# A change to a kernel

A Trainium2 kernel in Tile. Each change is traced through the code before it is run; then its result is given, and at the end why.

## The inputs

From the reference program:

~~~python
kernel_name = 'mk_adj_resnorm_d4_adj_512_0ef04c'
~~~

The reference program's inputs, by name, type and shape:

~~~text
x: float32 [128, 64, 512]
adj: float32 [128, 64, 64]
nodemask: bool [128, 64]
L0_gnn_W1: float32 [1024, 512]
L0_gnn_b1: float32 [1024]
L0_gnn_gamma: float32 [1024]
L0_gnn_beta: float32 [1024]
L0_gnn_W2: float32 [512, 1024]
L0_gnn_b2: float32 [512]
L1_gnn_w: float32 [512, 512]
L1_gnn_a: float32 [512]
L2_gnn_W1: float32 [512, 512]
L2_gnn_b1: float32 [512]
L2_gnn_W2: float32 [512, 512]
L2_gnn_b2: float32 [512]
L2_gnn_W3: float32 [512, 512]
L2_gnn_b3: float32 [512]
L3_gnn_W_qkv: float32 [512, 1536]
L3_gnn_W_out: float32 [512, 512]
L3_gnn_b_out: float32 [512]
~~~

## The kernel

This version passes the check below. Parts that the changes do not touch are left out, as marked.

~~~python
from contextlib import ExitStack, nullcontext
import concourse.bass as bass
import concourse.tile as tile
from concourse import mybir
from concourse.masks import make_identity
from concourse._compat import with_exitstack
FP = mybir.dt.float32
U8 = mybir.dt.uint8
AF = mybir.ActivationFunctionType
ALU = mybir.AluOpType
AX = mybir.AxisListType
P = 128
C = 64
D = 512
DH = 1024
HEADS = 8
G = 4
T = G * P
KD = D // P
Q = 256
EPS = 1e-5
BIG = 3.4028234663852886e38
TINY = 1.1754943508222875e-38
LA = LD = LG = 0.33
B11, B21, B22, T1, T2, T3, T4 = range(7)
ORDER = (B11, T1, T2, B21, T3, B22, T4)
RING = 20
# ... lines 28 to 56 left out
):
    nc = tc.nc
    NT = x.shape[0]
    NPAIR = NT // P
    NGRP = NPAIR // G
    SCALE = 64 ** -0.5
    const = ctx.enter_context(tc.tile_pool(name="const", bufs=1))
    wring = ctx.enter_context(tc.tile_pool(name="wring", bufs=RING))
    xp = ctx.enter_context(tc.tile_pool(name="xp", bufs=3))
    big = ctx.enter_context(tc.tile_pool(name="big", bufs=8))
    sp = ctx.enter_context(tc.tile_pool(name="sp", bufs=3))
    work = ctx.enter_context(tc.tile_pool(name="work", bufs=7))
    grp = ctx.enter_context(tc.tile_pool(name="grp", bufs=2))
    small = ctx.enter_context(tc.tile_pool(name="small", bufs=4))
    dram = ctx.enter_context(tc.tile_pool(name="dram", bufs=1, space=bass.MemoryType.DRAM))
    ps_acc = ctx.enter_context(tc.tile_pool(name="ps_acc", bufs=4, space=bass.MemoryType.PSUM))
    ps_gt = ctx.enter_context(tc.tile_pool(name="ps_gt", bufs=4, space=bass.MemoryType.PSUM))
    ident = const.tile([P, P], FP, name="ident")
    make_identity(nc, ident)
    ones = const.tile([P, P], FP, name="ones")
    nc.vector.memset(ones, 1.0)
    eps_t = const.tile([P, 1], FP, name="eps_t")
    nc.vector.memset(eps_t, EPS)
    identc = const.tile([P, C], FP, name="identc")
    nc.vector.tensor_add(identc, ident[:, 0:C], ident[:, C:P])
    def in_turn(*engines):
        stack = ExitStack()
        for e in engines:
            before = next((i for i in reversed(nc.cur_bb.bb.instructions) if i.engine == e), None)
            if before is not None:
                stack.enter_context(tc.issue_after(before))
        return stack
    PE, DVE, ACT, POOL, SP = (
# ... lines 90 to 93 left out
        def __init__(self, engine, kind):
            self.engine, self.kind = engine, kind
        def __getattr__(self, name):
            op = getattr(self.engine, name)
            if self.kind not in strict:
                return op
            def call(*args, **kwargs):
                with in_turn(self.kind):
                    return op(*args, **kwargs)
            return call
    ten, vec, act = Engine(nc.tensor, PE), Engine(nc.vector, DVE), Engine(nc.scalar, ACT)
    def load_group(q):
        g0 = q * 2 * G
        xg = xp.tile([P, G, D], FP, name=f"x_{q}", tag="x")
        xsrc = x[q * T : (q + 1) * T, :].rearrange("(p t) d -> t p d", t=P)
        atc = grp.tile([P, G, C], FP, name=f"atc_{q}", tag="atc", bufs=3)
# ... lines 110 to 114 left out
        else:
            load_adn(g)
            wb = grp.tile([P, G, C], FP, name=f"wb_{q}", tag="wb", bufs=1)
# ... lines 118 to 127 left out
    def load_adn(g):
        g0 = g["q"] * 2 * G
        g["adn"] = grp.tile([P, G, C], FP, name=f"adn_{g['q']}", tag="adn", bufs=2)
        nc.sync.dma_start(out=g["adn"], in_=adj[g0 : g0 + 2 * G].rearrange("(p g) i e -> (g i) p e", g=2))
    def load_atx(g):
        g0 = g["q"] * 2 * G
        atx = grp.tile([P, 2, C], FP, name=f"atx_{g['q']}", tag="atx", bufs=3)
        for h in range(2):
            nc.sync.dma_start(
                out=atx[h * C : (h + 1) * C],
                in_=adjT[g0 : g0 + 2 * G].rearrange("(a z) e i -> z e a i", z=4)[1 + h],
            )
        g["atx"] = atx
    def load_masks(g):
        q = g["q"]
        mj = grp.tile([P, 2, 2, C], U8, name=f"mj_{q}", tag="mj", bufs=3)
# ... lines 144 to 148 left out
        mr = grp.tile([P, G, C], U8, name=f"mr_{q}", tag="mr", bufs=3)
# ... lines 150 to 156 left out
    def load_row(src, n, name):
        t = const.tile([P, n], FP, name=name)
        nc.gpsimd.dma_start(out=t, in_=src.partition_broadcast(P))
        return t
    def load_col(src, n, name):
        t = const.tile([P, n], FP, name=name)
        nc.gpsimd.dma_start(out=t, in_=src.rearrange("(c p) -> p c", p=P))
        return t
    b1_bc = const.tile([P, DH], FP, name="b1_bc")
    ga_col = load_col(gamma, DH // P, "ga_col")
    be_col = load_col(beta, DH // P, "be_col")
    wa_bc = const.tile([P, D], FP, name="wa_bc")
    bw_bc = const.tile([P, D], FP, name="bw_bc")
    mcol = const.tile([P, NPAIR], FP, name="mcol")
    mi = const.tile([P, NPAIR], FP, name="mi")
    mcol8 = const.tile([P, NPAIR], U8, name="mcol8")
    mi8 = const.tile([P, NPAIR], U8, name="mi8")
    def load_masks_cols():
        nc.gpsimd.dma_start(out=mcol8, in_=mask_col)
        nc.gpsimd.dma_start(out=mi8, in_=mask_i)
    class Weight:
        def __init__(self, src, col0, name, halves=1, scaled=False):
            self.src, self.col0, self.name, self.halves, self.scaled = src, col0, name, halves, scaled
            self.kept = []
        def quad_src(self, u, k, n):
            r0, c0 = (u * 2 + k) * 2 * P, self.col0 + n * Q
            return self.src[r0 : r0 + 2 * P, c0 : c0 + Q].rearrange("(c p) n -> p c n", p=P)
        def tile(self, what, q, u):
            return wring.tile([P, 2, Q], FP, name=f"{self.name}{what}_{q}_{u}", tag="wq")
        def load(self, q, what, u):
            t = self.tile(f"w{what}", q, u)
            if what < 3 and not self.scaled:
                k, n = ((0, 0), (1, 0), (1, 1))[what]
                nc.sync.dma_start(out=t, in_=self.quad_src(u, k, n))
            else:
                nc.sync.dma_start(out=t, in_=self.kept[u][what])
            return t
        def load_quads(self, q=0):
            quads = []
            for u in range(self.halves):
                b = {}
                for k, n in ((0, 0), (1, 0), (0, 1), (1, 1)):
                    b[k, n] = self.tile(f"b{k}{n}", q, u)
                    nc.sync.dma_start(out=b[k, n], in_=self.quad_src(u, k, n))
                quads.append(b)
            return quads
        def make(self, quads):
            for got in self.making(quads):
                pass
            return got
        def making(self, quads):
            got = [[None] * self.halves for _ in range(7)]
            to_keep = []
            for u, b in enumerate(quads):
                t1, t2, t3, t4 = (self.tile(f"t{n}", 0, u) for n in range(1, 5))
# ... lines 212 to 220 left out
                for what, t in (whole | made if self.scaled else made).items():
                    kept[what] = dram.tile([P, 2, Q], FP, name=f"{self.name}k{what}_{u}", tag=f"{self.name}k{what}_{u}")
# ... lines 223 to 230 left out
        def load_raw(self):
            self.raw = []
            for u in range(self.halves):
                t = big.tile([P, 4, 2, Q], FP, name=f"{self.name}r_{u}", tag="big")
                for n, (k, m) in enumerate(((0, 0), (0, 1), (1, 1), (1, 0))):
                    nc.sync.dma_start(out=t[:, n], in_=self.quad_src(u, k, m))
                self.raw.append(t)
        def scale(self):
            self.quads = []
            for u, raw in enumerate(self.raw):
                s = big.tile([P, 4, 2, Q], FP, name=f"{self.name}s_{u}", tag="big")
# ... lines 242 to 251 left out
        def beta_times(self):
            bb = sp.tile([P, DH // P, P], FP, name="bb", tag="s")
            nc.gpsimd.tensor_copy(bb, be_col.unsqueeze(2).to_broadcast([P, DH // P, P]))
            ps = ps_acc.tile([P, 2, Q], FP, name="bwps", tag="acc")
# ... lines 256 to 268 left out
    w_g = [Weight(t, 0, f"gw{'abc'[n]}") for n, t in enumerate((gW1, gW2, gW3))]
# ... lines 270 to 273 left out
    class Stream:
        def __init__(self, uses):
# ... lines 276 to 286 left out
            self.uses = uses
        def pump(self, uses=None):
            end = len(self.todo) - uses if uses else 0
            while len(self.todo) > end and self.held + self.todo[0][3] <= RING:
# ... lines 291 to 300 left out
        def make(self, wt, q):
            if q == 0 and wt in self.to_make:
                with in_turn(DVE):
                    self.here[wt, 0] = wt.make(self.to_make.pop(wt))
        def make_half(self, wt):
            with in_turn(DVE):
                if wt in self.to_make:
                    self.half = wt.making(self.to_make.pop(wt))
                    next(self.half)
                else:
                    self.here[wt, 0] = next(self.half)
        def keep(self, wt):
            wt.make(by_pairs[wt])
            self.held -= 4 * wt.halves
            self.pump()
        def used(self, wt):
            self.held -= 4 if not wt.scaled else 0
            self.pump()
        def take(self, wt, q, what):
            self.pump()
            at = self.uses.index((wt, q))
            if what == ORDER[3] and at + 1 < len(self.uses):
                self.make(*self.uses[at + 1])
            if q == 0:
                self.make(wt, q)
            if q > 0:
                return self.here.pop((wt, q, what))
            return self.here[wt, q][what]
        def done(self, wt, q, what):
            if q > 0:
                self.held -= wt.halves
            else:
                self.held -= 2 if what == ORDER[0] else 1
            self.pump()
    def load_wa():
        a_bc = work.tile([P, D], FP, name="a_bc", tag="w")
        nc.gpsimd.dma_start(out=a_bc, in_=a.partition_broadcast(P))
        wr = []
        for c in range(KD):
            t = work.tile([P, D], FP, name=f"wr_{c}", tag="w")
            nc.sync.dma_start(out=t, in_=w[c * P : (c + 1) * P, :])
            wr.append(t)
        return a_bc, wr
    def make_wa(a_bc, wr):
        wa_col = small.tile([P, KD], FP, name="wa_col", tag="wa_col", bufs=1)
        for c in range(KD):
            vec.scalar_tensor_tensor(
                wr[c], wr[c], 1.0, a_bc, ALU.mult, ALU.mult, accum_out=wa_col[:, c : c + 1]
            )
        dg = work.tile([P, KD, P], FP, name="wa_diag", tag="w")
        for c in range(KD):
            vec.tensor_scalar_mul(dg[:, c, :], ident, wa_col[:, c : c + 1])
        return dg
    def spread_wa(dg):
        ps = ps_gt.tile([P, D], FP, name="wa_ps", tag="gt")
        ten.matmul(ps, ones, dg.rearrange("p c d -> p (c d)"), start=True, stop=True)
        act.copy(wa_bc, ps)
    def bcast(t, n):
        return t.unsqueeze(2).to_broadcast([P, n, C])
    def row2(t, c0):
        return t[:, c0 : c0 + Q].unsqueeze(1).to_broadcast([P, 2, Q])
    def rstd(mv, n, key, at=slice(None)):
        rs = small.tile([P, n], FP, name=f"rs_{key}", tag="rs")
        act.activation(rs[:, at], mv[:, at, 1], AF.Sqrt, bias=eps_t)
        vec.reciprocal(rs[:, at], rs[:, at])
        return rs
    def layer_norm(xg, key, pairs=range(G), late=()):
        mv = small.tile([P, G, 2], FP, name=f"mv_{key}", tag="mv")
        for p in pairs:
            st = small.tile([P, 6], FP, name=f"st_{key}_{p}", tag="st")
            vec.bn_stats(st, xg[:, p, :])
            vec.bn_aggr(mv[:, p, :], st)
        rs = rstd(mv, G, key, slice(pairs[0], pairs[-1] + 1))
        def scale(ps):
            for p in ps:
                vec.tensor_scalar(
                    xg[:, p, :], xg[:, p, :], mv[:, p, 0:1], rs[:, p : p + 1], ALU.subtract, ALU.mult
                )
        scale(p for p in pairs if p not in late)
        return lambda: scale(late)
    def graph_T(src, mat, dst, duo, key, both=False):
        ps = [ps_gt.tile([P, 4, 2, C], FP, name=f"gt_{key}_{duo}_{g}", tag="gt") for g in range(2)]
# ... lines 383 to 399 left out
    last_add = {}
    def newest(engine):
        return next(i for i in reversed(nc.cur_bb.bb.instructions) if i.engine == engine)
    def behind(key):
        return tc.issue_after(last_add[key]) if key in last_add else nullcontext()
    class Left:
        def __init__(self, key):
            self.key = key
            self.t = big.tile([P, KD, T], FP, name=f"aT_{key}", tag="big")
        def quad(self, m, k):
            return self.t[:, 2 * k : 2 * k + 2, m * Q : (m + 1) * Q]
        def sums(self):
            s = sp.tile([P, 3, 2, Q], FP, name=f"s_{self.key}", tag="s")
            s1, s2, s4 = (s[:, n] for n in range(3))
            s3 = self.quad(1, 0)
            vec.tensor_add(s1, s3, self.quad(1, 1))
            vec.tensor_sub(s2, s1, self.quad(0, 0))
            vec.tensor_sub(s3, self.quad(0, 0), s3)
            vec.tensor_sub(s4, self.quad(0, 1), s2)
            self.left = {
                B11: self.quad(0, 0), B21: self.quad(0, 1), B22: s4, T4: self.quad(1, 1),
                T1: s1, T2: s2, T3: s3,
            }
            return self
    def product(acc, lefts, wt_q, what, first, last, flipped):
        ws = stream.take(*wt_q, what)
        n_k = 2 * len(lefts)
# ... lines 427 to 439 left out
    def multiply(lefts, wt_q, dst, key, flipped=False, res=None, stops=(3,), then=None, held={}):
        acc = [ps_acc.tile([P, 2, Q], FP, name=f"{n}_{key}", tag="acc") for n in "ab"]
        def snap(ps, m, n, what):
            t = work.tile([P, 2, Q], FP, name=f"{what}_{key}", tag="w")
            last_add[f"{key}.{what}"] = (act.copy(t, ps) if res is None else vec.tensor_add(t, ps, res(m, n))).ins
            return t
        pa, pc = acc
        product(pa, lefts, wt_q, B11, True, False, flipped)
        s1 = snap(pa, 0, 0, "u1")
        if 1 in stops:
            yield
        product(pc, lefts, wt_q, T1, True, False, flipped)
        s5 = snap(pc, 1, 1, "u5")
        if 2 in stops:
            yield
        product(pa, lefts, wt_q, T2, False, False, flipped)
        s2 = snap(pa, 0, 1, "u2")
        last_add[f"{key}.p3"] = newest(PE)
        if 3 in stops:
            yield
        pb = ps_acc.tile([P, 2, Q], FP, name=f"c_{key}", tag="acc")
        product(pb, lefts, wt_q, B21, True, True, flipped)
        with behind(held.get(4)):
            vec.tensor_add(dst(0, 0), pb, s1)
        if then:
            then(0, 0, dst(0, 0))
        if 4 in stops:
            yield
        product(pa, lefts, wt_q, T3, False, False, flipped)
        last_add[f"{key}.d"] = vec.tensor_add(dst(1, 1), pa, s5).ins
        if then:
            then(1, 1, dst(1, 1))
        last_add[f"{key}.p5"] = newest(PE)
        if 5 in stops:
            yield
        product(pc, lefts, wt_q, B22, False, True, flipped)
        last_add[f"{key}.p6"] = newest(PE)
        with behind(held.get(6)):
            last_add[key] = vec.tensor_add(dst(0, 1), pc, s2).ins
        if then:
            then(0, 1, dst(0, 1))
        if 6 in stops:
            yield
        product(pa, lefts, wt_q, T4, False, True, flipped)
        last_add[f"{key}.p7"] = newest(PE)
        if then:
            then(1, 0, pa)
        elif res is None:
            act.copy(dst(1, 0), pa)
        else:
            vec.tensor_add(dst(1, 0), pa, res(1, 0))
    def whole(gen):
        for _ in gen:
            pass
    def nat(t):
        return lambda m, n: t[:, 2 * m : 2 * m + 2, n * Q : (n + 1) * Q]
    def turned(t):
        return lambda m, n: t[:, 2 * n : 2 * n + 2, m * Q : (m + 1) * Q]
    def along(dst, src):
        n, B = src.shape[1], 32
        vec.transpose(dst, bcast(src, n))
        for g in range(2):
            for b in range(2):
                here, there = (slice(g * C + k * B, g * C + (k + 1) * B) for k in (b, 1 - b))
                done = vec.transpose(
                    dst[there, :, b * B : (b + 1) * B], src[here].unsqueeze(2).to_broadcast([B, n, B])
                )
        return done
    def prepare(g):
        q, atc = g["q"], g["atc"]
        ht = grp.tile([P, G, C], FP, name=f"ht_{q}", tag="ht", bufs=1)
        vec.tensor_scalar(ht, atc, 0.0, None, ALU.not_equal)
        db = small.tile([P, 2, G], FP, name=f"db_{q}", tag="db")
        vec.reduce_sum(db[:, 1], ht, axis=AX.X)
        hn = grp.tile([P, 2, G, C], FP, name=f"hn_{q}", tag="hn", bufs=1)
        deg = small.tile([P, G], FP, name=f"deg_{q}", tag="deg")
        rowsum = small.tile([P, G], FP, name=f"rowsum_{q}", tag="rowsum")
        def by_rows():
            vec.tensor_scalar(hn[:, 0], g["adn"], 0.0, None, ALU.not_equal)
            vec.reduce_sum(deg, hn[:, 0], axis=AX.X)
            vec.reduce_sum(rowsum, g["adn"], axis=AX.X)
        inv = small.tile([P, 2, G], FP, name=f"inv_{q}", tag="inv")
        def inverse(dst, src):
            vec.tensor_scalar_max(dst, src, TINY)
            vec.reciprocal(dst, dst)
            vec.scalar_tensor_tensor(dst, src, 0.0, dst, ALU.is_gt, ALU.mult)
# ... lines 526 to 535 left out
        cs = small.tile([P, G], FP, name=f"cs_{q}", tag="cs")
        g["cs"], g["rowsum"] = cs, rowsum
        if q > 0:
            if q > 2:
                yield
            rb = grp.tile([P, G, C], FP, name=f"rb_{q}", tag="rb", bufs=1)
            with behind(f"wo_{q - 3}.d"):
                along(rb, inv[:, 0])
        hb = grp.tile([P, G, C], FP, name=f"hb_{q}", tag="hb", bufs=1)
        vec.tensor_mul(hb, ht, bcast(inv[:, 1], G))
        yield
        sm = grp.tile([P, G, C], FP, name=f"smat_{q}", tag="smat", bufs=2)
        s_ps = [ps_gt.tile([P, G, C], FP, name=f"sps_{q}_{h}", tag="gt") for h in range(2)]
# ... lines 549 to 559 left out
        if q == 0:
            yield
            d_ps = [ps_gt.tile([P, G], FP, name=f"dps_{q}_{h}", tag="gt") for h in range(2)]
# ... lines 563 to 577 left out
    def prepare_masks(g):
        q = g["q"]
        mj, mr = g["mj"], g["mr"]
        neg = grp.tile([P, 2, 2, C], FP, name=f"neg_{q}", tag="neg", bufs=1)
# ... lines 582 to 586 left out
        m2 = grp.tile([P, G, C], FP, name=f"m2_{q}", tag="m2", bufs=1)
# ... lines 588 to 593 left out
        g["neg"] = neg
    def shifted(g, key):
        with behind(key):
            for p in range(G):
                vec.tensor_add(g["x"][:, p, :], g["x"][:, p, :], gb3_bc)
            prepare_masks(g)
    def first_half(g):
        q, xg = g["q"], g["x"]
        pair = lambda p: xg[:, p, :]
        left = Left(f"l0_{q}")
        for duo in range(2):
# ... lines 605 to 607 left out
        h = [big.tile([P, 2, DH], FP, name=f"h_{q}_{m}", tag="big") for m in range(2)]
        for n in range(2):
# ... lines 610 to 618 left out
            if n == 0:
                st = small.tile([P, G, 2, 6], FP, name=f"sth_{q}", tag="sth", bufs=2)
# ... lines 621 to 634 left out
        for m in range(2):
            mv = small.tile([P, 2, 2], FP, name=f"mvh_{q}_{m}", tag="mvh")
# ... lines 637 to 645 left out
        for duo in range(2):
# ... lines 647 to 658 left out
        for left in lefts:
# ... lines 660 to 666 left out
        s4 = small.tile([P, G], FP, name=f"s4_{q}", tag="s4")
        for p in range(G):
            prod = work.tile([P, D], FP, name=f"xwa_{q}_{p}", tag="w")
# ... lines 670 to 672 left out
        e = grp.tile([P, G, C], FP, name=f"e_{q}", tag="e", bufs=1)
        along(e, s4)
        t = grp.tile([P, G, C], FP, name=f"t_{q}", tag="t", bufs=1)
# ... lines 676 to 681 left out
        tn = grp.tile([P, G, C], FP, name=f"tn_{q}", tag="tn", bufs=1)
# ... lines 683 to 685 left out
        den = small.tile([P, G], FP, name=f"den_{q}", tag="den")
        vec.reduce_sum(den, tn, axis=AX.X)
        vec.reciprocal(den, den)
        rd = grp.tile([P, G, C], FP, name=f"rd_{q}", tag="rd", bufs=1)
# ... lines 690 to 692 left out
        left = Left(f"l1_{q}")
        for duo in range(2):
# ... lines 695 to 699 left out
        last_add[f"l1s_{q}"] = next(
            i for i in reversed(nc.cur_bb.bb.instructions) if i.engine == DVE
        )
        y = big.tile([P, G, D], FP, name=f"y_{q}", tag="big")
        for _ in multiply([left], (w_l1, q), nat(y), f"l1w_{q}", stops=(5,)):
            yield "p1"
        for p in range(G):
            vec.scalar_tensor_tensor(
                xg[:, p, :], y[:, p, :], g["rowsum"][:, p : p + 1], xg[:, p, :], ALU.mult, ALU.add
            )
        rest = layer_norm(xg, f"l1_{q}", late=(2, 3))
# ... lines 711 to 714 left out
    def row_ratio(g, tn, at):
        n = tn.shape[1]
        ratio = small.tile([P, n], FP, name=f"ratio_{g['q']}_{at.start}", tag="ratio")
        vec.reduce_sum(ratio, tn, axis=AX.X)
        vec.reciprocal(ratio, ratio)
        vec.tensor_mul(ratio, ratio, g["rowsum"][:, at])
        return ratio
    def doubled(g):
        for p in range(G):
            vec.scalar_tensor_tensor(
                g["x"][:, p, :], g["x"][:, p, :], 2.0, b2_bc, ALU.mult, ALU.add
            )
    def constant(g):
        for p in range(G):
            vec.scalar_tensor_tensor(
                g["x"][:, p, :], bw_bc, g["cs"][:, p : p + 1], g["x"][:, p, :], ALU.mult, ALU.add
            )
    def rows_of(p, ts, quads, u0=0, u1=None, ps=None, ns=range(2)):
        if ps is None:
            ps = ps_acc.tile([P, 2, Q], FP, name=f"pp_{p}", tag="acc")
        us = range(len(ts))[u0:u1]
        for n in ns:
            for u in us:
                for c in range(KD):
                    ten.matmul(
                        ps[:, n, :], ts[u][:, c, p * P : (p + 1) * P], quads[u][c // 2, n][:, c % 2],
                        start=(n == 0 and u == 0 and c == 0), stop=(u == len(ts) - 1 and c == KD - 1),
                        skip_group_check=True,
                    )
        return ps
    def first_group(g):
        q, xg = g["q"], g["x"]
        pair = lambda p: xg[:, p, :]
        def stats(mv, st, at, src):
            vec.bn_stats(st, src)
            vec.bn_aggr(mv[:, at, :], st)
        def normed(dst, mv, rs, at):
            vec.tensor_scalar(dst, dst, mv[:, at, 0:1], rs[:, at : at + 1], ALU.subtract, ALU.mult)
        def root(mv, key):
            rs = small.tile([P, 2], FP, name=f"rs_{key}", tag="rs")
            act.activation(rs, mv[:, :, 1], AF.Sqrt, bias=eps_t)
            return rs
        left = Left("l0_0")
        for duo in range(2):
# ... lines 759 to 761 left out
        h = [big.tile([P, 2, DH], FP, name=f"h_0_{m}", tag="big") for m in range(2)]
        sth = small.tile([P, G, 2, 6], FP, name="sth_0", tag="sth", bufs=2)
        def hidden(p, n):
            ps = ps0 if p == n == 0 else rows_of(p, [left.t], by_pairs[w_1[n]])
            hp = h[p // 2][:, p % 2, n * D : (n + 1) * D]
            vec.scalar_tensor_tensor(
                hp, ps.rearrange("p n f -> p (n f)"), g["inv"][:, 0, p : p + 1], b1_bc[:, n * D : (n + 1) * D],
                ALU.mult, ALU.add,
            )
            act.activation(hp, hp, AF.Relu)
        def h_stats(p, n):
            vec.bn_stats(sth[:, p, n, :], h[p // 2][:, p % 2, n * D : (n + 1) * D])
        for p in range(G):
            hidden(p, 0)
# ... lines 776 to 780 left out
        for m in range(2):
            mv = small.tile([P, 2, 2], FP, name=f"mvh_0_{m}", tag="mvh")
# ... lines 783 to 798 left out
        for duo in range(2):
# ... lines 800 to 805 left out
        s4 = small.tile([P, G], FP, name="s4_0", tag="s4")
        e = grp.tile([P, G, C], FP, name="e_0", tag="e", bufs=1)
        t = grp.tile([P, G, C], FP, name="t_0", tag="t", bufs=1)
        tn = grp.tile([P, G, C], FP, name="tn_0", tag="tn", bufs=1)
        ratios = {}
        mvs = [small.tile([P, 2, 2], FP, name=f"mv_l0_0_{d}", tag="mvp") for d in range(2)]
        def out_of_2(p, ps):
            vec.scalar_tensor_tensor(
                pair(p), ps.rearrange("p n f -> p (n f)"), g["inv"][:, 0, p : p + 1], pair(p), ALU.mult, ALU.add
            )
            st = small.tile([P, 6], FP, name=f"st_l0_0_{p}", tag="st")
            stats(mvs[p // 2], st, p % 2, pair(p))
        def scored(d):
            rs = root(mvs[d], f"l0_0_{d}")
            vec.reciprocal(rs, rs)
            for p in range(2 * d, 2 * d + 2):
                normed(pair(p), mvs[d], rs, p % 2)
            for p in range(2 * d, 2 * d + 2):
                prod = work.tile([P, D], FP, name=f"xwa_0_{p}", tag="w")
                vec.scalar_tensor_tensor(
                    prod, pair(p), 1.0, wa_bc, ALU.mult, ALU.mult, accum_out=s4[:, p : p + 1]
                )
            at = slice(2 * d, 2 * d + 2)
            along(e[:, at], s4[:, at])
        def attention(d):
            at = slice(2 * d, 2 * d + 2)
            vec.tensor_add(t[:, at], e[:, at], bcast(s4[:, at], 2))
            act.activation(t[:, at], t[:, at], AF.Tanh, scale=0.125)
            vec.scalar_tensor_tensor(t[:, at], t[:, at], 0.1, t[:, at], ALU.mult, ALU.max)
            act.activation(t[:, at], t[:, at], AF.Exp, scale=8.0)
            vec.tensor_mul(tn[:, at], t[:, at], g["adn"][:, at])
            vec.tensor_mul(t[:, at], t[:, at], g["atc"][:, at])
            ratios[d] = row_ratio(g, tn[:, at], at)
# ... lines 839 to 845 left out
        ps = rows_of(2, hts, w2)
# ... lines 847 to 850 left out
        ps = rows_of(3, hts, w2, 0, 1)
# ... lines 852 to 855 left out
        left = Left("l1_0")
# ... lines 857 to 860 left out
        mvs = [small.tile([P, 2, 2], FP, name=f"mv_l1_0_{d}", tag="mvp") for d in range(2)]
        def out_of_l1(p):
            ps = rows_of(p, [left.t], by_pairs[w_l1])
            vec.scalar_tensor_tensor(
                pair(p), ps.rearrange("p n f -> p (n f)"), ratios[p // 2][:, p % 2 : p % 2 + 1], pair(p), ALU.mult, ALU.add
            )
            st = small.tile([P, 6], FP, name=f"st_l1_0_{p}", tag="st")
            stats(mvs[p // 2], st, p % 2, pair(p))
        def normed_l1(d):
            rs = root(mvs[d], f"l1_0_{d}")
            vec.reciprocal(rs, rs)
            for p in range(2):
                normed(pair(2 * d + p), mvs[d], rs, p)
# ... lines 874 to 888 left out
    def second_half(g):
        q, xg = g["q"], g["x"]
        pair = lambda p: xg[:, p, :]
        left = Left(f"l2_{q}")
        for duo in range(2):
            graph_T(pair, g["atc"], left.t, duo, f"l2_{q}")
        alone = q == 0 or q == NGRP - 1
        if alone:
            left.sums()
        yield "gt"
        if not alone:
            with behind(f"l0w10_{q + 1}.u2"):
                left.sums()
        h1 = Left(f"h1_{q}")
        def relu(m, n, src):
            for c in range(2):
                act.activation(
                    turned(h1.t)(m, n)[:, c], src[:, c], AF.Relu, bias=gb1_col[:, 2 * n + c : 2 * n + c + 1]
                )
        for _ in multiply([left], (w_g[0], q), turned(h1.t), f"l2a_{q}", flipped=True, then=relu if q == 0 else None):
            yield "l2a1"
        if q > 0:
            for c in range(KD):
                act.activation(h1.t[:, c, :], h1.t[:, c, :], AF.Relu, bias=gb1_col[:, c : c + 1])
        h1.sums()
        yield "l2a"
        g2 = big.tile([P, G, D], FP, name=f"g2_{q}", tag="big")
        for _ in multiply([h1], (w_g[1], q), nat(g2), f"l2b_{q}"):
            yield "l2b1"
        yield "l2b"
        adt = grp.tile([P, G, C], FP, name=f"adt_{q}", tag="adt", bufs=1)
        act.activation(adt, g["atc"], AF.Exp, scale=-1.0)
        g["adt"] = adt
        if alone:
            shifted(g, f"l2b_{q}")
        yield "gb3"
        h2 = Left(f"h2_{q}")
        for c2 in range(2):
            ps = [ps_gt.tile([P, 2, G, C], FP, name=f"gth2_{q}_{c2}_{h}", tag="gt") for h in range(2)]
            for c in range(2):
                for p in range(G):
                    for f in range(2):
                        for h in range(2):
                            rows, c0 = slice(h * C, (h + 1) * C), (2 * c2 + c) * P + f * C
                            ten.matmul(
                                ps[h][f * C : (f + 1) * C, c, p, :],
                                g2[rows, p, c0 : c0 + C], g["atc"][rows, p, :], start=True, stop=True,
                            )
            for c in range(2):
                k = 2 * c2 + c
                o = h2.t[:, k, :].rearrange("p (d h t) -> p d h t", d=2, h=2)
                for h in range(2):
                    act.activation(
                        o[:, :, h, :], ps[h][:, c].rearrange("p (d a) i -> p d (a i)", d=2),
                        AF.Relu, bias=gb2_col[:, k : k + 1],
                    )
        if not alone:
            shifted(g, f"l0w2_{q + 1}.u2")
        h2.sums()
        yield "gh"
        g3 = big.tile([P, G, D], FP, name=f"g3_{q}", tag="big")
        gen = multiply([h2], (w_g[2], q), nat(g3), f"l2c_{q}", stops=(3, 5),
            held={4: f"e_{q + 1}", 6: f"t_{q + 1}"})
        next(gen)
        yield "l2c1"
        next(gen)
        yield "l2c2"
        whole(gen)
        yield "l2c"
        for duo in range(2):
            pool, tag = (ps_acc, "acc") if q == 0 else (ps_gt, "gt")
            ps = [pool.tile([P, D], FP, name=f"agg_{q}_{duo}_{p}", tag=tag) for p in range(2)]
            for h in range(2):
                for p in range(2):
                    rows = slice(p * C, (p + 1) * C)
                    mat = g["atc"][rows, 2 * duo + p, :] if p == h else g["atx"][rows, duo, :]
                    ten.matmul(
                        ps[p][h * C : (h + 1) * C, :], mat, g3[rows, 2 * duo + h, :], start=True, stop=True
                    )
            last_add[f"agg_{q}.p"] = newest(PE)
            for p in range(2):
                xr = xg[:, 2 * duo + p, :]
                last_add[f"agg_{q}"] = vec.tensor_add(xr, ps[p], xr).ins
        yield "agg"
        with behind(f"wo_{q - 1}" if q > 0 else "l1s_1") if q < NGRP - 1 else nullcontext():
            layer_norm(xg, f"l2_{q}")
        left = Left(f"xT_{q}")
        for duo in range(2):
            ps = [ps_gt.tile([P, KD, 2, C], FP, name=f"xtp_{q}_{duo}_{h}", tag="gt") for h in range(2)]
            for c in range(KD):
                for p in range(2):
                    for h in range(2):
                        rows = slice(h * C, (h + 1) * C)
                        with behind("l1w_1.p6") if q == 0 else nullcontext():
                            ten.transpose(
                                ps[h][:, c, p, :], xg[rows, 2 * duo + p, c * P : (c + 1) * P], identc[rows]
                            )
            o = left.t[:, :, duo * Q : (duo + 1) * Q].rearrange("p c (a g i) -> p c a g i", a=2, g=2)
            for h in range(2):
                act.copy(o[:, :, :, h, :], ps[h])
        left.sums()
        yield "xT"
        qT = big.tile([P, KD, T], FP, name=f"qT_{q}", tag="big")
        for _ in multiply([left], (w_q, q), turned(qT), f"q_{q}", flipped=True, stops=(5,)):
            yield "q1"
        with behind(f"q_{q}"):
            vec.tensor_add(xg, xg, bo_bc.unsqueeze(1).to_broadcast([P, G, D]))
        yield "q"
        kT = big.tile([P, KD, T], FP, name=f"kT_{q}", tag="big")
        for _ in multiply([left], (w_k, q), turned(kT), f"k_{q}", flipped=True):
            yield "k1"
        yield "k"
        probs = [scores(g, duo, qT, kT) for duo in range(2)]
        yield "dots"
        v = big.tile([P, G, D], FP, name=f"v_{q}", tag="big")
        if q == NGRP - 1:
            yield from last_rows(g, probs, v, left)
            return
        for _ in multiply([left], (w_v, q), nat(v), f"v_{q}"):
            yield "v1"
        yield "v"
# ... lines 1010 to 1012 left out
        yield "soft"
        with behind(f"l0w10_{q + 2}" if q < NGRP - 2 else f"v_{q}"):
            softmax(g, 1, probs[1], (1,))
        yield "soft2"
        pts = [turn_probs(g, duo, probs[duo]) for duo in range(2)]
        yield "ptp"
        left = Left(f"oT_{q}")
        taken(0, attend(g, 0, pts[0], v), left)
        ps = attend(g, 1, pts[1], v)
        yield "pv"
# ... lines 1023 to 1029 left out
        for n in range(2):
            with behind(f"l2c_{q + 1}.p{5 + 2 * n}"):
                next(gen)
            yield f"o{n + 2}"
        whole(gen)
        yield "o"
        with behind(f"q_{q + 1}"):
            o = out[q * T : (q + 1) * T, :].rearrange("(p t) d -> t p d", t=P)
            layer_norm(xg, f"l3_{q}")
            nc.sync.dma_start(out=o, in_=xg)
        yield "ln3"
    def last_rows(g, probs, v, left):
        q, xg = g["q"], g["x"]
        o = out[q * T : (q + 1) * T, :].rearrange("(p t) d -> t p d", t=P)
        gen = multiply([left], (w_v, q), nat(v), f"v_{q}", stops=(3, 6))
        next(gen)
        yield "v1"
        steps = [[softmax_steps(g, duo, probs[duo], h2) for h2 in range(2)] for duo in range(2)]
        for n in range(2):
            for h2 in range(2):
                next(steps[0][h2])
        for n in range(2):
            next(steps[1][0])
        for h2 in range(2):
            next(steps[0][h2])
        next(gen)
        yield "v2"
        left = Left(f"oT_{q}")
        pts = turn_probs(g, 0, probs[0])
        whole(gen)
        yield "v"
        taken(0, attend(g, 0, pts, v), left)
        for n in range(2):
            next(steps[1][1])
        for h2 in range(2):
            next(steps[1][h2])
        yield "pv0"
        def projected(p, ps=None, n=None):
            return rows_of(p, [left.t], stream.here[w_o, q], ps=ps, ns=range(2) if n is None else (n,))
        def added(p, ps, n=None):
            cols = slice(0, D) if n is None else slice(n * Q, (n + 1) * Q)
            row = xg[:, p, cols]
            vec.tensor_add(row, ps.rearrange("p n f -> p (n f)")[:, cols], row)
        def written(p):
            layer_norm(xg, f"l3_{q}_{p}", (p,))
            nc.sync.dma_start(out=o[:, p], in_=xg[:, p])
        ps = projected(0)
        pts = turn_probs(g, 1, probs[1])
        added(0, ps)
        written(0)
        yield "o1"
        ps = projected(1, n=0)
        taken(1, attend(g, 1, pts, v), left)
        ps = projected(1, ps, n=1)
        added(1, ps)
        written(1)
        yield "pv1"
        added(2, projected(2))
        written(2)
        st = small.tile([P, 2, 6], FP, name="st_last", tag="st_last", bufs=1)
        ps = None
        for n in range(2):
            ps = projected(3, ps, n=n)
            added(3, ps, n)
            vec.bn_stats(st[:, n], xg[:, 3, n * Q : (n + 1) * Q])
        mv = small.tile([P, 1, 2], FP, name="mv_last", tag="mv_last", bufs=1)
        vec.bn_aggr(mv[:, 0, :], st.rearrange("p n s -> p (n s)"))
        rs = rstd(mv, 1, "last")
        vec.tensor_scalar(xg[:, 3], xg[:, 3], mv[:, 0, 0:1], rs[:, 0:1], ALU.subtract, ALU.mult)
        nc.sync.dma_start(out=o[:, 3], in_=xg[:, 3])
        yield "o"
    def softmax_steps(g, duo, ds, h2):
        d, key = ds[h2], f"{g['q']}_{duo}_{h2}"
        mx = small.tile([P, 8], FP, name=f"mx_{key}", tag="mx")
        vec.reduce_max(mx, d, axis=AX.X)
        yield
        vec.tensor_sub(d, d, bcast(mx, 8))
        act.activation(d, d, AF.Exp)
        yield
        sm = small.tile([P, 8], FP, name=f"sum_{key}", tag="sum")
        vec.reduce_sum(sm, d, axis=AX.X)
        vec.reciprocal(sm, sm)
        vec.tensor_mul(d, d, bcast(sm, 8))
        yield
    def scores(g, duo, qT, kT):
        q = g["q"]
        ps = [ps_gt.tile([P, 512], FP, name=f"dot_{q}_{duo}_{h2}", tag="gt") for h2 in range(2)]
        for hc in range(4):
            for gg in range(2):
                for p in range(2):
                    t0, c0 = (2 * duo + p) * P + gg * C, (2 * hc + gg) * C
                    for h2 in range(2):
                        rows = slice(h2 * C, (h2 + 1) * C)
                        ten.matmul(
                            ps[h2][p * C : (p + 1) * C, c0 : c0 + C],
                            qT[rows, hc, t0 : t0 + C],
                            kT[rows, hc, t0 : t0 + C],
                            start=True,
                            stop=True,
                        )
        ds = []
        for h2 in range(2):
            key = f"{q}_{duo}_{h2}"
            d = work.tile([P, 8, C], FP, name=f"sm_{key}", tag="w")
# ... lines 1134 to 1142 left out
        return ds
    def softmax(g, duo, ds, h2s):
        for h2 in h2s:
            whole(softmax_steps(g, duo, ds, h2))
    def turn_probs(g, duo, probs):
        q = g["q"]
        ps = [ps_gt.tile([P, HEADS, C], FP, name=f"ptp_{q}_{duo}_{p}", tag="gt") for p in range(2)]
        for h2 in range(2):
            for hc in range(4):
                for p in range(2):
                    rows = slice(p * C, (p + 1) * C)
                    ten.transpose(
                        ps[p][:, h2 * 4 + hc, :],
                        probs[h2][rows, 2 * hc : 2 * hc + 2, :].rearrange("p a j -> p (a j)"), identc[rows],
                    )
        pts = []
        for p in range(2):
            pt = work.tile([P, HEADS, C], FP, name=f"pt_{q}_{duo}_{p}", tag="w")
            vec.tensor_add(
                pt, ps[p], g["adt"][:, 2 * duo + p, :].unsqueeze(1).to_broadcast([P, HEADS, C])
            )
            pts.append(pt)
        return pts
    def attend(g, duo, pts, v):
        q = g["q"]
        ps = [ps_acc.tile([P, 4, 2, C], FP, name=f"pv_{q}_{duo}_{gg}", tag="acc") for gg in range(2)]
        for hc in range(4):
            for p in range(2):
                for h2 in range(2):
                    hd = 2 * hc + h2
                    for gg in range(2):
                        rows = slice(gg * C, (gg + 1) * C)
                        ten.matmul(
                            ps[gg][h2 * C : (h2 + 1) * C, hc, p, :],
                            v[rows, 2 * duo + p, hd * C : (hd + 1) * C],
                            pts[p][rows, h2 * 4 + hc, :],
                            start=True,
                            stop=True,
                        )
        return ps
    def taken(duo, ps, left):
        o4 = left.t[:, :, duo * Q : (duo + 1) * Q].rearrange("p c (a g i) -> p c a g i", a=2, g=2)
        for gg in range(2):
            act.mul(o4[:, :, :, gg, :], ps[gg], LA)
    start = """
        a0.c1 prep0 keep0 rest a0.w1a keep1 a0.w1b rows0 bw0 a0.c20 wa bw0 a0.c21 doubled0 constant0 rows1 a0.w20 keep2 wa
        a0.w21 prep1 a0.sc0 a0.w22 a0.ss0 a1.c1 a0.w23 doubled1 a0.w24 a0.c30 a0.sc1 a1.w1a1 a0.l10 a0.ss1 a0.l11 a1.w1a2
# ... lines 1190 to 1204 left out
    rest_last = "t.v1 t.v2 t.v t.pv0 t.o1 t.pv1 t.o".split()
    orders = {1: step_1, NGRP: step_last, NGRP + 1: rest_last}
    lag = {"a": 0, "b": 1, "t": 2}
    todo = []
    for what in start:
# ... lines 1210 to 1212 left out
        elif what[-1].isdigit():
            todo.append((what[:-1], int(what[-1]), None))
        else:
            todo.append((what, 0, None))
    n_start = len(todo)
    for step in range(1, NGRP + 2):
        for what in orders.get(step, order):
# ... lines 1220 to 1306 left out
):
# ... lines 1308 to 1310 left out
    N, C_, D_ = np.shape(x)
# ... lines 1312 to 1343 left out
    for name, v in ins.items():
        v = np.ascontiguousarray(v)
        arrays[f"in_{name}_dram"] = v
        args[name] = nc.dram_tensor(
            f"in_{name}_dram", v.shape, mybir.dt.from_np(v.dtype), kind="ExternalInput"
        ).ap()
    args["out"] = nc.dram_tensor("out_0_dram", (N * C, D), FP, kind="ExternalOutput").ap()
# ... lines 1351 to 1355 left out
~~~

## The check

Each version is built for the chip and then run in the instruction-level simulator with its race detector on. The run must end, and the outputs must be finite and agree with the reference within bounds. A version can fail by a data race, a semaphore race, a deadlock, NaN or inf, wrong values, a read of memory that it has not written, or a refusal by the build. The simulator fills memory that was never written with NaN and refuses most reads of bytes that still belong to an earlier tile. Tile gives a tile its slot at its first write; tiles of one tag take their slots in the order in which the code first writes them, while other ready work may be reordered; a deadlock over slots is found when the kernel is built. The race detector takes semaphore waits and drains, with what follows from them, as order. Queue order serves between TensorE's matmuls and transposes, except in the row-tile case below; on another engine it does not order a compute instruction's write after an earlier compute instruction's read, whatever the distance. It also counts as data races, when nothing orders them, two engines on one PSUM bank and 32-partition quadrant, reads included; two matmuls from different row tiles of one tiling mode into one bank and quadrant; and two Pool instructions in which different Q7 cores both read or both write the same 16 partitions, the cores being counted from each operand's start partition. A wait on an engine's compute instruction covers its earlier compute instructions. Most reads of SBUF or PSUM bytes last written under another tensor's name are refused, padding included.

## Change 1, to the kernel above

~~~diff
--- before.py
+++ after.py
@@ -905,9 +905,9 @@
                 act.activation(
                     turned(h1.t)(m, n)[:, c], src[:, c], AF.Relu, bias=gb1_col[:, 2 * n + c : 2 * n + c + 1]
                 )
-        for _ in multiply([left], (w_g[0], q), turned(h1.t), f"l2a_{q}", flipped=True, then=relu if q == 0 else None):
+        for _ in multiply([left], (w_g[0], q), turned(h1.t), f"l2a_{q}", flipped=True, then=relu if alone else None):
             yield "l2a1"
-        if q > 0:
+        if not alone:
             for c in range(KD):
                 act.activation(h1.t[:, c, :], h1.t[:, c, :], AF.Relu, bias=gb1_col[:, c : c + 1])
         h1.sums()
@@ -919,7 +919,7 @@
         adt = grp.tile([P, G, C], FP, name=f"adt_{q}", tag="adt", bufs=1)
         act.activation(adt, g["atc"], AF.Exp, scale=-1.0)
         g["adt"] = adt
-        if alone:
+        if q == 0:
             shifted(g, f"l2b_{q}")
         yield "gb3"
         h2 = Left(f"h2_{q}")
@@ -938,13 +938,17 @@
                 k = 2 * c2 + c
                 o = h2.t[:, k, :].rearrange("p (d h t) -> p d h t", d=2, h=2)
                 for h in range(2):
-                    act.activation(
-                        o[:, :, h, :], ps[h][:, c].rearrange("p (d a) i -> p d (a i)", d=2),
-                        AF.Relu, bias=gb2_col[:, k : k + 1],
-                    )
+                    cols = ps[h][:, c].rearrange("p (d a) i -> p d (a i)", d=2)
+                    if q == NGRP - 1 and h == 1:
+                        vec.tensor_scalar(o[:, :, h, :], cols, gb2_col[:, k : k + 1], 0.0, ALU.add, ALU.max)
+                    else:
+                        act.activation(o[:, :, h, :], cols, AF.Relu, bias=gb2_col[:, k : k + 1])
         if not alone:
             shifted(g, f"l0w2_{q + 1}.u2")
         h2.sums()
+        if q == NGRP - 1:
+            last_add["h2s"] = newest(DVE)
+            shifted(g, "h2s")
         yield "gh"
         g3 = big.tile([P, G, D], FP, name=f"g3_{q}", tag="big")
         gen = multiply([h2], (w_g[2], q), nat(g3), f"l2c_{q}", stops=(3, 5),
@@ -985,7 +989,10 @@
                             )
             o = left.t[:, :, duo * Q : (duo + 1) * Q].rearrange("p c (a g i) -> p c a g i", a=2, g=2)
             for h in range(2):
-                act.copy(o[:, :, :, h, :], ps[h])
+                if q == NGRP - 1 and h == 1:
+                    vec.tensor_copy(o[:, :, :, h, :], ps[h])
+                else:
+                    act.copy(o[:, :, :, h, :], ps[h])
         left.sums()
         yield "xT"
         qT = big.tile([P, KD, T], FP, name=f"qT_{q}", tag="big")
@@ -1058,21 +1065,27 @@
         pts = turn_probs(g, 0, probs[0])
         whole(gen)
         yield "v"
-        taken(0, attend(g, 0, pts, v), left)
-        for n in range(2):
+        next(steps[1][1])
+        with in_turn(ACT):
+            taken(0, attend(g, 0, pts, v), left, both=True)
+        with in_turn(ACT):
             next(steps[1][1])
         for h2 in range(2):
             next(steps[1][h2])
         yield "pv0"
         def projected(p, ps=None, n=None):
             return rows_of(p, [left.t], stream.here[w_o, q], ps=ps, ns=range(2) if n is None else (n,))
-        def added(p, ps, n=None):
-            cols = slice(0, D) if n is None else slice(n * Q, (n + 1) * Q)
-            row = xg[:, p, cols]
-            vec.tensor_add(row, ps.rearrange("p n f -> p (n f)")[:, cols], row)
+        def added(p, ps):
+            row = xg[:, p]
+            vec.tensor_add(row, ps.rearrange("p n f -> p (n f)"), row)
         def written(p):
             layer_norm(xg, f"l3_{q}_{p}", (p,))
             nc.sync.dma_start(out=o[:, p], in_=xg[:, p])
+        st = small.tile([P, 2, 6], FP, name="st_last", tag="st_last", bufs=1)
+        def half(n, ps):
+            row = xg[:, 3, n * Q : (n + 1) * Q]
+            vec.tensor_add(row, ps[:, n], row)
+            vec.bn_stats(st[:, n], row)
         ps = projected(0)
         pts = turn_probs(g, 1, probs[1])
         added(0, ps)
@@ -1085,18 +1098,27 @@
         written(1)
         yield "pv1"
         added(2, projected(2))
-        written(2)
-        st = small.tile([P, 2, 6], FP, name="st_last", tag="st_last", bufs=1)
-        ps = None
+        ps = [projected(3, n=n) for n in range(2)]
+        mv = small.tile([P, 2, 2], FP, name="mv_last", tag="mv_last", bufs=1)
+        s2 = small.tile([P, 6], FP, name="st_last2", tag="st", bufs=4)
+        vec.bn_stats(s2, xg[:, 2])
+        vec.bn_aggr(mv[:, 0, :], s2)
+        rs = small.tile([P, 2], FP, name="rs_last", tag="rs_last", bufs=1)
+        act.activation(rs[:, 0:1], mv[:, 0:1, 1], AF.Sqrt, bias=eps_t)
+        half(0, ps[0])
+        vec.reciprocal(rs[:, 0:1], rs[:, 0:1])
+        vec.tensor_scalar(xg[:, 2], xg[:, 2], mv[:, 0, 0:1], rs[:, 0:1], ALU.subtract, ALU.mult)
+        nc.sync.dma_start(out=o[:, 2], in_=xg[:, 2])
+        half(1, ps[1])
+        vec.bn_aggr(mv[:, 1, :], st.rearrange("p n s -> p (n s)"))
+        act.activation(rs[:, 1:2], mv[:, 1:2, 1], AF.Sqrt, bias=eps_t)
+        vec.reciprocal(rs[:, 1:2], rs[:, 1:2])
         for n in range(2):
-            ps = projected(3, ps, n=n)
-            added(3, ps, n)
-            vec.bn_stats(st[:, n], xg[:, 3, n * Q : (n + 1) * Q])
-        mv = small.tile([P, 1, 2], FP, name="mv_last", tag="mv_last", bufs=1)
-        vec.bn_aggr(mv[:, 0, :], st.rearrange("p n s -> p (n s)"))
-        rs = rstd(mv, 1, "last")
-        vec.tensor_scalar(xg[:, 3], xg[:, 3], mv[:, 0, 0:1], rs[:, 0:1], ALU.subtract, ALU.mult)
-        nc.sync.dma_start(out=o[:, 3], in_=xg[:, 3])
+            cols = slice(n * Q, (n + 1) * Q)
+            vec.tensor_scalar(
+                xg[:, 3, cols], xg[:, 3, cols], mv[:, 1, 0:1], rs[:, 1:2], ALU.subtract, ALU.mult
+            )
+            (nc.sync, nc.scalar)[n].dma_start(out=o[:, 3, cols], in_=xg[:, 3, cols])
         yield "o"
     def softmax_steps(g, duo, ds, h2):
         d, key = ds[h2], f"{g['q']}_{duo}_{h2}"
@@ -1180,10 +1202,13 @@
                             stop=True,
                         )
         return ps
-    def taken(duo, ps, left):
+    def taken(duo, ps, left, both=False):
         o4 = left.t[:, :, duo * Q : (duo + 1) * Q].rearrange("p c (a g i) -> p c a g i", a=2, g=2)
         for gg in range(2):
-            act.mul(o4[:, :, :, gg, :], ps[gg], LA)
+            if both and gg == 1:
+                vec.tensor_scalar_mul(o4[:, :, :, gg, :], ps[gg], LA)
+            else:
+                act.mul(o4[:, :, :, gg, :], ps[gg], LA)
     start = """
         a0.c1 prep0 keep0 rest a0.w1a keep1 a0.w1b rows0 bw0 a0.c20 wa bw0 a0.c21 doubled0 constant0 rows1 a0.w20 keep2 wa
         a0.w21 prep1 a0.sc0 a0.w22 a0.ss0 a1.c1 a0.w23 doubled1 a0.w24 a0.c30 a0.sc1 a1.w1a1 a0.l10 a0.ss1 a0.l11 a1.w1a2
~~~

### Trace

1. The diff, hunk by hunk.
- Hunk 1: the fused `relu` of `l2a` now runs for `alone` (q = 0 and q = NGRP-1); the whole-row Relu loop runs for `not alone`. Touches `h1.t`, PSUM `pa`.
- Hunk 2: the early `shifted` runs for q = 0 only. Touches `xg`, tags `neg`, `m2`.
- Hunk 3: last group, h = 1: bias and Relu move to VectorE, reading `ps[1]` (tag `gt`); `shifted(g, "h2s")` follows `h2.sums()`.
- Hunk 4: last group, h = 1: the `xT` evacuation moves to VectorE.
- Hunk 5: `last_rows` reorders softmax steps, adds `in_turn(ACT)`, `both=True`, `half`, and moves the `st_last` tile() call.
- Hunk 6: the tail is rewritten: two PSUM tiles for pair 3 (tag `acc`), `mv_last` [P,2,2], `st_last2` (tag `st`), `rs_last`, two stores.
- Hunk 7: `taken` gets a VectorE branch for gg = 1.

2. Hunk 1. Does every quad of `h1.t` get bias and Relu exactly once? With `then` set, `multiply` calls `then(0, 0, ...)`, `then(1, 1, ...)`, `then(0, 1, ...)` on SBUF after each add, and `then(1, 0, pa)` from PSUM in place of the copy. `turned(h1.t)(m, n)[:, c]` is chunk k = 2n+c, and the bias is `gb1_col[:, 2 * n + c]`, the same column that the loop uses for chunk c. The cases: q = 0 fused and no loop, middle q loop only, last q fused and no loop. The final read of `pa` by ScalarE follows the T4 matmuls, which follow the VectorE read for `dst(1, 1)`; Tile tracks both on the tile. One Relu per quad.

3. Hunks 2 and 3, `shifted`. Calls per group: q = 0 at "gb3"; middle q through `if not alone`; last q after `h2.sums()`. One each, unless NGRP = 1, and the code names `l1s_1` and `wo_{q - 3}`, which point to several groups. Does anything between the old and the new place use `xg`, `neg` or `m2`? The `gth2` matmuls read `g2` and `g["atc"]`; `h2.sums()` reads `h2.t`. The next use of `xg` is `vec.tensor_add(xr, ps[p], xr)` at "agg", and `scores` comes later still. Can `behind("h2s")` form a cycle? `newest(DVE)` is `vec.tensor_sub(s4, ...)`, traced earlier and independent of `xg`; the edge points backwards in trace order. The body of `prepare_masks` is left out. Its bufs=1 tiles are first written one stage later, beside the place where middle groups write them, which eases slot waits.

4. Hunk 3, the VectorE Relu. `tensor_scalar(o, cols, gb2_col[:, k : k + 1], 0.0, ALU.add, ALU.max)` is max(x + b, 0), equal to Relu with bias. Operands: one PSUM tensor input, one SBUF pointer scalar, one immediate. The Trainium skill, "PSUM — Partial Sum Buffer", allows VectorE one tensor input from PSUM and does not count pointer scalars. Shapes: `o[:, :, h, :]` is [P,2,128]; `ps[h][:, c]` is [P,4,64] regrouped to [P,2,128]. Bank conflict? Each `ps[h]` is 2·4·64·4 = 2048 bytes, a full bank, and the two are live tiles. ScalarE reads only `ps[0]`, VectorE only `ps[1]`. The SBUF writes are columns h = 0 and h = 1 of `o`, disjoint.

5. Hunks 4 and 7. `xtp` tiles are 4·2·64·4 = 2048 bytes each; `pv` tiles are the same size. One engine reads each bank. Output `o[:, :, :, h, :]` has shape [P,4,2,64], three free dims, matching `ps[h]`. `tensor_copy` fp32 to fp32 and `tensor_scalar_mul(..., LA)` give the values of `act.copy` and `act.mul`. `taken(1, ...)` and the middle groups keep `both=False`.

6. Hunk 5, step counts. `softmax_steps` has three yields. `steps[1][1]`: one `next` before `taken`, one inside `in_turn(ACT)`, one in the `h2` loop, three in total as before. `steps[1][0]`: two earlier, one in the loop. `turn_probs(g, 1, probs[1])` comes after "pv0", so both halves are normalised. The `in_turn(ACT)` edges point to the ScalarE instruction traced just before: first `act.copy(dst(1, 0), pa)` of `v`, then the `act.mul` of gg = 0. Both edges point backwards in trace order, and the `act.mul` does not need the later Exp, so no cycle arises. Tag `mx` has 4 slots for keys 0_0, 0_1, 1_0, 1_1, written in the same order as before.

7. Hunk 6, PSUM accumulation for pair 3. `ps = [projected(3, n=n) for n in range(2)]` passes `ps=None` both times, so `rows_of` allocates a new `acc` tile for each n. The flag is `start=(n == 0 and u == 0 and c == 0)`.
- n = 0: c = 0 has start true, which clears the bits of its bank; c = 1..3 accumulate into `ps[0][:, 0]`. Correct.
- n = 1: start is false for c = 0, 1, 2, 3. Before the change the loop passed `ps` on, `projected(3, ps, n=n)`, so the start of n = 0 had cleared the same bank and c = 0 of n = 1 overwrote columns 256..511. Now `ps[1]` is another bank, since both tiles are live, and no start clears it.

The Trainium skill, "PSUM — Partial Sum Buffer", states that a group whose first matmul lacks `first_mm` adds onto whatever is there wherever an earlier matmul left the bit set, and that the bits belong to physical PSUM.

8. What state do columns 256..511 of that bank hold? The recent `acc` tiles are `pp_0`, `pp_1`, two `pv` tiles, `pp_2`, then the two `pp_3`, over 4 slots. A `pp` tile ends with both halves written, bits set. A `pv` tile has start true on every matmul, each clearing the bank on its two quadrants; the last per `h2` is hc = 3, p = 1, columns 448..511, which stay set. Whichever slot `ps[1]` takes, at least 64 of its columns have set bits over finite sums of an earlier tile. So the c = 0 matmul adds onto stale data there. `skip_group_check=True` is on the matmul, so the group check is switched off for it by the printed line.

9. Which class follows? The accumulate takes in bytes last written under another tile's name, and the check refuses most reads of bytes that still belong to an earlier tile. If the accumulate counts as that read, the run stops at this matmul or at `vec.tensor_add(row, ps[:, n], row)` in `half(1, ...)`. If it counts only as a write, the stale finite sums flow into `xg[:, 3, 256:512]`, the statistics and the output rows of pair 3. The Trainium skill does not say how the simulator books an accumulate. The simulator follows the written-bits, and all 256 columns are written under the new name before VectorE reads them, which favours finite wrong sums.

10. The rest of the tail. `s2` uses tag `st` with bufs=4, equal to the pool's 4. `mv[:, 0, :]` is written before `mv[:, 0:1, 1]` is read; `st[:, 0]` and `st[:, 1]` are written by `half` before `bn_aggr`; `rs[:, 1:2]` is written before use. The two stores cover disjoint columns of `o[:, 3]`, and ScalarE's queue may issue a DMA. `acc` holds at most `pp_2` and two `pp_3`, 3 of 4 slots. SBUF growth is a few dozen bytes.

11. Weighing. Steps 2 to 6 and 10 close. The missing start on the fresh bank of `ps[1]` is certain on every schedule and falls at the end of the run. The forecast is finite wrong values in the last 128 output rows, with a refused stale read as the second candidate.

Verdict before the run: it gives wrong values (chance of passing: 5 in 100).

### Result

The version read memory that it had not written, or went out of bounds.

~~~text
RuntimeError: Attempt to read data for psum tensor pp_3_26794 (id: 1274) accessed memory that's potentially conflicting with
  - pv_15_1_1_26730 (line 1190, id: 1271)
~~~

## Trying a fix

Step 7 found this fault, and step 9 named the refusal. `pp_3_26794` is the n = 1 tile of pair 3, and `pv_15_1_1_26730` is the earlier owner. The repair has to supply a start for the first half of each fresh tile.

~~~diff
--- before.py
+++ after.py
@@ -731,4 +731,5 @@
             )
     def rows_of(p, ts, quads, u0=0, u1=None, ps=None, ns=range(2)):
+        first = ns[0] if ps is None else 0
         if ps is None:
             ps = ps_acc.tile([P, 2, Q], FP, name=f"pp_{p}", tag="acc")
@@ -739,5 +740,5 @@
                     ten.matmul(
                         ps[:, n, :], ts[u][:, c, p * P : (p + 1) * P], quads[u][c // 2, n][:, c % 2],
-                        start=(n == 0 and u == 0 and c == 0), stop=(u == len(ts) - 1 and c == KD - 1),
+                        start=(n == first and u == 0 and c == 0), stop=(u == len(ts) - 1 and c == KD - 1),
                         skip_group_check=True,
                     )
~~~

The n = 1 call with no tile passed in now sets start at c = 0, so the bank's bits are cleared and the old `pv` sums are overwritten. Calls that pass a tile, and fresh calls that begin at n = 0, keep their flags. No tile or byte is added. The remaining risk is a second fault in the rewritten tail or in left-out lines, hidden because the run stopped here; it weighs little. Chance of passing: 88 in 100.

The patched version passed the check.

The passing run confirms that the missing start for n = 1 was the whole of what the check refused, and that nothing behind it in the rewritten tail fails. The patch cures the fault: c = 0 of the first half written into each fresh tile of these calls clears its bank and overwrites. It gives up no part of the change and adds no order. The patched version was not run on a chip, and no hunk was tested alone.

## Why change 1 failed

A TensorE write without start adds wherever the written-bit is set, and the bits belong to the physical bank, as the Trainium skill, "PSUM — Partial Sum Buffer", states. An add takes in the old bytes, and the check refuses most reads of bytes last written under another tensor's name, this one among them. Before the change, both halves of pair 3 shared one tile, whose n = 0 start had cleared the bank. A chip would be harmed too: it adds onto the stale sums and raises no error.

The trace in hindsight. Steps 7 and 8 found the cause; step 9 leaned to the wrong class, and step 11 carried it into the forecast. Step 9 argued that "all 256 columns are written under the new name before VectorE reads them, which favours finite wrong sums". That tests only the read in `half(1, ...)` and assumes that the accumulate is booked as a pure write.

Step 9 itself said that the accumulate "takes in bytes last written under another tile's name". With the written-bits followed and such a read refused by the check's stated rule, this points to a stop at the c = 0 matmul, before any sum with stale data in it reaches an output. The stale read should have ranked above wrong values.

Step 8's count of columns 448 to 511, 64 columns, holds. It left the slot open between `pp` and `pv` tiles, and either kind leaves set bits there. Step 10's view that the rest of the tail is sound is borne out by the patched version, which passed.

To carry over. When a change stops passing a PSUM tile from one call to the next, evaluate the `start` expression for the first matmul into each new tile. A first matmul without start over set bits takes in the earlier tile's bytes, so under this check forecast a refused stale read ahead of wrong values.
